# A change to a kernel

A Trainium2 kernel in Tile for eight cores. Each change is traced through the code before it is run; then its result is given, and at the end why.

## The inputs

From the reference program:

~~~python
kernel_name = 'mk_cond_resid_d2_seqx_r4_3406df'
~~~

The reference program's inputs, by name, type and shape, before any split over the cores:

~~~text
x: bfloat16 [8, 256, 512]
cond_2048: bfloat16 [8, 512]
L0_cond_W_emb: bfloat16 [512, 1024]
L0_cond_b_emb: bfloat16 [1024]
L0_cond_g_norm: bfloat16 [512]
L0_cond_W_qkv: bfloat16 [512, 1536]
L0_cond_g_q: bfloat16 [32]
L0_cond_g_k: bfloat16 [32]
L0_cond_W_out: bfloat16 [512, 512]
L1_cond_Wq: bfloat16 [16, 256, 16]
L1_cond_Wk: bfloat16 [16, 256, 16]
L1_cond_Wv: bfloat16 [16, 256, 16]
L1_cond_Wo: bfloat16 [256, 256]
~~~

## The kernel

This version passes the check below.

~~~python
from contextlib import ExitStack
from concourse import bass, mybir
from concourse.libnrt import (
    PhysicalAddress,
    get_dma_mask_from_physical,
    logical_to_physical_core_id,
)
BF = mybir.dt.bfloat16
F32 = mybir.dt.float32
ACT = mybir.ActivationFunctionType
OP = mybir.AluOpType
AX = mybir.AxisListType
ET = mybir.EngineType
CORES = 8
def input_shard_spec():
    b8 = ("core_a", "core_b", "hbm")
    return {"x": (b8, None, None), "cond_2048": (b8, None)}
def kernel(tc, ins, outs):
    nc = tc.nc
    out = outs[0]
    x, cond = ins["x"], ins["cond_2048"]
    with ExitStack() as st:
        P = st.enter_context(tc.sbuf_pool(name="sb", bufs=1))
        W = st.enter_context(tc.sbuf_pool(name="work", bufs=3))
        PS = st.enter_context(tc.psum_pool(name="ps", bufs=1))
        PQ = tc.psum_pool(name="pq", bufs=1)
        pqs = PQ.__enter__()
        def proj(c):
            return pqs.tile([128, 512], F32, name=f"proj{c}", tag=f"proj{c}", bufs=1)
        def pair(dtype=F32):
            n = 512 if dtype == F32 else 1024
            return PS.tile([128, n], dtype, name="pair", tag="pair", bufs=2)
        def av():
            return PS.tile([128, 512], F32, name="av", tag="av", bufs=1)
        def mix(dtype=F32):
            n = 512 if dtype == F32 else 1024
            return PS.tile([128, n], dtype, name="mix", tag="mix", bufs=1)
        every = P.tile([128, CORES, 1024], BF, name="every")
        osb = P.tile([128, 2, 2, 256], BF, name="osb")
        nc.scalar.preload_act_table_set("natural_log_exp_and_others")
        xs = P.tile([128, 2, 512], BF, name="xs")
        cst = P.tile([16, 128], BF, name="cst")
        cg = P.tile([2, 128], BF, name="cg")
        hrow = P.tile([1, 512], BF, name="hrow")
        wemb = P.tile([128, 4, 1024], BF, name="wemb")
        wqkv = P.tile([128, 4, 1536], BF, name="wqkv")
        wout = P.tile([128, 4, 512], BF, name="wout")
        w1 = P.tile([128, 2, 64], BF, name="w1")
        wo = P.tile([16, 16, 256], BF, name="wo")
        hbc = P.tile([128, 512], BF, name="hbc")
        ident = P.tile([128, 128], BF, name="ident")
        we = ins["L0_cond_W_emb"][:, :].rearrange("(c p) n -> p c n", p=128)
        wq = ins["L0_cond_W_qkv"][:, :].rearrange("(c p) n -> p c n", p=128)
        nc.gpsimd.memset(ident[:], 0.0)
        nc.gpsimd.affine_select(out=ident[:], in_=ident[:], compare_op=OP.not_equal, fill=1.0,
                                base=0, pattern=[[-1, 128]], channel_multiplier=1)
        nc.gpsimd.memset(w1[:], 0.0)
        with tc.manual_schedule(engines={ET.SP}):
            nc.sync.dma_start(out=xs[:, 0, :], in_=x[0, 0:128, :])
            nc.scalar.dma_start(out=xs[:, 1, :], in_=x[0, 128:256, :])
            nc.sync.dma_start(out=cst[0:4, :], in_=cond[:, :].rearrange("o (c p) -> (o c) p", p=128))
            nc.scalar.dma_start(out=cst[4:8, :], in_=ins["L0_cond_g_norm"][:].rearrange("(c p) -> c p", p=128))
            nc.scalar.dma_start(out=cst[8:16, :], in_=ins["L0_cond_b_emb"][:].rearrange("(c p) -> c p", p=128))
            for k in range(4):
                nc.sync.dma_start(out=wemb[:, k, :], in_=we[:, k, :])
            for hf in range(2):
                for i in range(2):
                    s = slice(i * 512 + hf * 256, i * 512 + hf * 256 + 256)
                    nc.sync.dma_start(out=wqkv[:, :, s], in_=wq[:, :, s])
                if hf == 0:
                    nc.sync.dma_start(out=wqkv[:, :, 1024:1536], in_=wq[:, :, 1024:1536])
            for i, n in enumerate("qkv"):
                d = (0, 32, 48)[i]
                nc.sync.dma_start(out=w1[:, :, d:d + 16], in_=ins["L1_cond_W" + n][1, :, :].rearrange("(c p) n -> p c n", p=128))
            nc.sync.dma_start(out=wout[:], in_=ins["L0_cond_W_out"][:, :].rearrange("(c p) n -> p c n", p=128))
            nc.sync.dma_start(out=wo[:], in_=ins["L1_cond_Wo"][:, :].rearrange("(g d) n -> d g n", d=16))
        nc.gpsimd.dma_start(out=hrow[:], in_=cond[:, :])
        for i, n in enumerate(("L0_cond_g_q", "L0_cond_g_k")):
            nc.gpsimd.dma_start(out=cg[i:i + 1, :].rearrange("o (r d) -> o r d", d=32),
                                in_=ins[n][:].rearrange("(o r d) -> o r d", o=1, r=1).broadcast_to([1, 4, 32]))
        warm = P.tile([128, 512], BF, name="warm")
        nc.vector.memset(warm[:], 0.0)
        eps = P.tile([128, 1], F32, name="eps")
        nc.vector.memset(eps[:], 1e-6)
        hsel = P.tile([128, 4], BF, name="hsel")
        nc.vector.memset(hsel[:], 0.0)
        for r in range(4):
            nc.vector.memset(hsel[32 * r:32 * r + 32, r:r + 1], 1.0 / 32)
        ones = P.tile([1, 128], BF, name="ones")
        nc.vector.memset(ones[:], 1.0)
        v = P.tile([128, 2, 16, 33], BF, name="v")
        nc.vector.memset(v[:, :, :, 32:33], 1.0)
        v1 = P.tile([128, 4, 17], BF, name="v1")
        nc.vector.memset(v1[:, :, 16:17], 1.0)
        qa = P.tile([128, 512], BF, name="qa")
        ka = P.tile([128, 512], BF, name="ka")
        nc.vector.memset(qa[:], 1.0)
        nc.vector.memset(ka[:], 0.0)
        ssq = P.tile([128, 2], F32, name="ssq")
        rstd = P.tile([128, 2], F32, name="rstd")
        lns = P.tile([128, 2], F32, name="lns")
        xn = P.tile([128, 2, 512], BF, name="xn")
        xT = P.tile([128, 4, 256], BF, name="xT")
        xm = P.tile([128, 4, 256], BF, name="xm")
        cc = P.tile([128, 8], F32, name="cc")
        ccol = P.tile([128, 4], BF, name="ccol")
        gcol = P.tile([128, 2], F32, name="gcol")
        gg = P.tile([128, 1], F32, name="gg")
        mod = P.tile([128, 8], F32, name="mod")
        amul = P.tile([128, 4], F32, name="amul")
        nbm = P.tile([128, 1], F32, name="nbm")
        b = P.tile([128, 512], F32, name="b")
        hmax = P.tile([128, 1], F32, name="hmax")
        pw = proj(0)
        def keep(n):
            for _ in range(n):
                nc.tensor.matmul(pw[:, 0:512], warm[:, 0:128], warm[:], start=True, stop=True)
        with tc.manual_schedule(engines={ET.PE, ET.Activation, ET.DVE}):
            keep(8)
            for t in range(2):
                junk = W.tile([128, 512], BF, name="junk")
                nc.scalar.activation(junk[:], xs[:, t, :], ACT.Square, accum_out=ssq[:, t:t + 1])
            nc.scalar.activation(lns[:], ssq[:], ACT.Ln, scale=1.0 / 512, bias=eps[:])
            nc.scalar.activation(rstd[:], lns[:], ACT.Exp, scale=-0.5)
            for t in range(2):
                nc.vector.tensor_scalar(xn[:, t, :], xs[:, t, :], rstd[:, t:t + 1], None, OP.mult)
            for h in range(2):
                pt = pair(BF)
                for i in range(2):
                    c = 2 * h + i
                    for t in range(2):
                        nc.tensor.transpose(pt[:, i * 256 + t * 128:i * 256 + (t + 1) * 128], xn[:, t, c * 128:(c + 1) * 128], ident[:])
                if h == 0:
                    nc.vector.tensor_copy(xT[:, 0:2, :].rearrange("p c q -> p (c q)"), pt[:, 0:512])
                else:
                    nc.scalar.copy(xT[:, 2:4, :].rearrange("p c q -> p (c q)"), pt[:, 0:512])
            pc = mix(BF)
            nc.tensor.transpose(pc[:, 0:8], cst[0:8, :], ident[0:8, 0:8])
            nc.vector.tensor_copy(ccol[:], pc[:, 0:4])
            nc.vector.tensor_copy(cc[:], pc[:, 0:8])
            ph = pair()
            nc.tensor.matmul(ph[:], ones[:], hrow[:], start=True, stop=True)
            pm = av()
            pmv = pm[:, 0:40].rearrange("p (c k) -> p c k", k=5)
            nc.tensor.matmul(pmv[:, :, 4], cst[:], ident[0:16, 8:16], start=True, stop=True)
            nc.scalar.copy(hbc[:], ph[:])
            pg = mix(BF)
            nc.tensor.transpose(pg[:, 0:2], cg[:], ident[0:2, 0:2])
            keep(2)
            for k in range(4):
                for c in range(8):
                    nc.tensor.matmul(pmv[:, c, k:k + 1], wemb[:, k, c * 128:(c + 1) * 128], ccol[:, k:k + 1],
                                     start=True, stop=True)
                keep((1, 1, 1, 4)[k])
            nc.vector.tensor_copy(gcol[:], pg[:, 0:2])
            nc.vector.tensor_tensor(gg[:], gcol[:, 0:1], gcol[:, 1:2], OP.mult)
            nc.vector.tensor_reduce(hmax[:], ph[:], AX.X, OP.max)
            nc.vector.tensor_scalar(nbm[:], hmax[:], 1.0, -1e30, OP.subtract, OP.mult)
            nc.vector.tensor_reduce(mod[:], pmv, AX.X, OP.add)
            nc.vector.scalar_tensor_tensor(amul[:], mod[:, 0:4], 1.0, cc[:, 4:8], OP.add, OP.mult)
            for c in range(4):
                if c == 2:
                    nc.scalar.activation(xm[:, c, :], xT[:, c, :], ACT.Identity, scale=amul[:, c:c + 1], bias=mod[:, 4 + c:5 + c])
                else:
                    nc.vector.tensor_scalar(xm[:, c, :], xT[:, c, :], amul[:, c:c + 1], mod[:, 4 + c:5 + c], OP.mult, OP.add)
        nc.gpsimd.tensor_scalar(b[:], hbc[:], 1.0, 1e30, OP.subtract, OP.mult)
        nc.gpsimd.tensor_copy(ka[32:33, :], b[32:33, :])
        b1 = P.tile([128, 512], BF, name="b1")
        b2 = P.tile([128, 512], BF, name="b2")
        r1 = P.tile([128, 512], F32, name="r1")
        nc.gpsimd.tensor_copy(b1[64:128, :], b[64:128, :])
        nc.gpsimd.tensor_tensor(ka[64:65, :], b[64:65, :], b1[64:65, :], OP.subtract)
        nc.gpsimd.tensor_tensor(r1[96:97, :], b[96:97, :], b1[96:97, :], OP.subtract)
        nc.gpsimd.tensor_copy(b2[96:97, :], r1[96:97, :])
        nc.gpsimd.tensor_tensor(ka[96:97, :], r1[96:97, :], b2[96:97, :], OP.subtract)
        for c in range(4):
            d = slice(c * 128, (c + 1) * 128)
            nc.gpsimd.tensor_tensor(wout[:, c, d], wout[:, c, d], ident[:], OP.add)
        woe = P.tile([16, 256], BF, name="woe")
        acc = P.tile([16, 8, 256], F32, name="acc")
        nc.gpsimd.tensor_tensor(acc[:], wo[:, 0:8, :], wo[:, 8:16, :], OP.add)
        nc.gpsimd.tensor_tensor(acc[:, 0:4], acc[:, 0:4], acc[:, 4:8], OP.add)
        nc.gpsimd.tensor_tensor(acc[:, 0:2], acc[:, 0:2], acc[:, 2:4], OP.add)
        nc.gpsimd.tensor_tensor(woe[:], acc[:, 0], acc[:, 1], OP.add)
        qk = P.tile([128, 4, 512], BF, name="qk")
        o = P.tile([128, 4, 2, 128], BF, name="o")
        live = {}
        def project(c):
            pq = live["pq", c] = proj(c)
            for i in range(2):
                for k in range(4):
                    nc.tensor.matmul(pq[:, i * 256:(i + 1) * 256],
                                     wqkv[:, k, i * 512 + c * 128:i * 512 + (c + 1) * 128], xm[:, k, :],
                                     start=(k == 0), stop=(k == 3))
        def evacuate(c):
            raw = live["raw", c] = W.tile([128, 512], F32, name="raw")
            nc.vector.tensor_copy(raw[:], live["pq", c][:])
        def square(c):
            sq = live["sq", c] = W.tile([128, 512], BF, name="sq")
            nc.scalar.activation(sq[:], live["raw", c][:], ACT.Square)
        def stats(*cs):
            n = len(cs)
            pss = mix()
            for i, c in enumerate(cs):
                for t in range(4):
                    d = i * 16 + t * 4
                    nc.tensor.matmul(pss[:, d:d + 4], live["sq", c][:, t * 128:(t + 1) * 128], hsel[:], start=True, stop=True)
            rs = W.tile([128, 16 * n], F32, name=f"rs{n}")
            nc.scalar.activation(rs[:], pss[:, 0:16 * n], ACT.Ln, bias=eps[:])
            nc.scalar.activation(rs[:], rs[:], ACT.Exp, scale=-0.5)
            for i, c in enumerate(cs):
                live["rs", c] = rs, i
            live["cs", cs[0]] = cs
        def split(c0):
            cs = live["cs", c0]
            n = len(cs)
            hi = W.tile([128, n, 4, 4, 1], BF, name=f"hi{n}")
            lo = W.tile([128, n, 4, 4, 1], BF, name=f"lo{n}")
            rv = live["rs", c0][0][:].rearrange("p (c t h o) -> p c t h o", c=n, t=4, o=1)
            nc.vector.tensor_copy(hi[:], rv)
            nc.vector.tensor_tensor(lo[:], rv, hi[:], OP.subtract)
            for i, c in enumerate(cs):
                live["hl", c] = hi[:, i], lo[:, i]
        def spread(c):
            pr = live["pr", c] = pair()
            for t in range(4):
                for n, part in enumerate(live["hl", c]):
                    for h in range(4):
                        nc.tensor.matmul(pr[32 * h:32 * h + 32, t * 128:(t + 1) * 128],
                                         part[:, t, h, :].broadcast_to([128, 32]), ident[:],
                                         start=(n == 0), stop=(n == 1))
        def normalize(c):
            raw, pr = live["raw", c], live["pr", c]
            nc.vector.scalar_tensor_tensor(qk[:, c, 0:256], raw[:, 0:256], gg[:], pr[:, 0:256], OP.mult, OP.mult)
            nc.vector.tensor_tensor(qk[:, c, 256:512], raw[:, 256:512], pr[:, 256:512], OP.mult)
        def values(t):
            pv = live["pv", t] = pair()
            for k in range(4):
                nc.tensor.matmul(pv[:], xm[:, k, t * 128:(t + 1) * 128], wqkv[:, k, 1024:1536],
                                 start=(k == 0), stop=(k == 3))
        def keep_values(t):
            nc.scalar.copy(v[:, t, :, 0:32], live["pv", t][:].rearrange("p (h d) -> p h d", d=32))
        def scores(c, p):
            S = big()
            Sv = S[:].rearrange("p (i j q) -> p i j q", i=2, j=2)
            for j in range(2):
                for i in range(2):
                    r = 2 * p + i
                    rr = slice(32 * r, 32 * r + 32)
                    nc.tensor.matmul(Sv[:, i, j, :], qk[rr, c, 256 + j * 128:256 + (j + 1) * 128], qk[rr, c, 0:256],
                                     start=True, stop=True)
            E = W.tile([128, 2, 2, 256], BF, name="E")
            nc.scalar.activation(E[:].rearrange("p i j q -> p (i j q)"), S[:], ACT.Exp, scale=32.0 ** -0.5)
            live["E", c, p] = E
        def weigh(c, p):
            E = live["E", c, p]
            if p == 0 and c:
                live["o", c] = av()
            pov = live["o", c][:, 0:264].rearrange("p (t h d) -> p t h d", t=2, h=4)
            for i in range(2):
                r = 2 * p + i
                for t in range(2):
                    for j in range(2):
                        nc.tensor.matmul(pov[:, t, r, :], E[:, i, j, t * 128:(t + 1) * 128], v[:, j, 4 * c + r, :],
                                         start=(j == 0), stop=(j == 1))
        def mean(c, lo, hi):
            n = hi - lo
            pov = live["o", c][:, 0:264].rearrange("p (t h d) -> p t h d", t=2, h=4)
            rz = W.tile([128, 2, n, 1], F32, name=f"rz{n}")
            nc.vector.reciprocal(rz[:], pov[:, :, lo:hi, 32:33])
            nc.vector.tensor_tensor(o[:, c, :, 32 * lo:32 * hi].rearrange("p t (h d) -> p t h d", h=n), pov[:, :, lo:hi, 0:32],
                                    rz[:].broadcast_to([128, 2, n, 32]), OP.mult)
        def filler(n):
            for i in range(n):
                nc.tensor.matmul(live["y"][i % 2][:, 0:256], warm[:, 0:128], warm[:, 0:256], start=False, stop=False)
        def filler_av(c, n):
            for i in range(n):
                nc.tensor.matmul(live["o", c][:, 264:512], warm[:, 0:128], warm[:, 0:248], start=True, stop=True)
        OG = P.tile([128, 4, 320], BF, name="OG")
        def turn(c):
            pt = mix()
            for t in range(2):
                nc.tensor.matmul(pt[:, t * 128:(t + 1) * 128], o[:, c, t, :], ident[:], start=True, stop=True)
            if c == 3:
                nc.scalar.copy(OG[:, c, 0:256], pt[:, 0:256])
                return
            to = nc.scalar.copy if c == 2 else nc.vector.tensor_copy
            for t in range(2):
                nc.tensor.matmul(pt[:, 256:320], o[:, c, t, :], w1[:, t, :], start=(t == 0), stop=(t == 1))
            to(OG[:, c, :], pt[:, 0:320])
        def compress(c):
            pg = mix()
            for t in range(2):
                nc.tensor.matmul(pg[:, 0:64], o[:, c, t, :], w1[:, t, :], start=(t == 0), stop=(t == 1))
            nc.vector.tensor_copy(OG[:, c, 256:320], pg[:, 0:64])
        def out_start():
            live["y"] = [pair(), pair()]
            for h in range(2):
                nc.tensor.matmul(live["y"][h][:], ident[:], xs[:, :, h * 256:h * 256 + 256], start=True, stop=False)
        def out_project(c, halves=(0, 1)):
            for h in halves:
                for t in range(2):
                    nc.tensor.matmul(live["y"][h][:, t * 256:(t + 1) * 256], OG[:, c, t * 128:(t + 1) * 128],
                                     wout[:, c, h * 256:h * 256 + 256], start=False, stop=False)
        with tc.manual_schedule(engines={ET.PE, ET.Activation, ET.DVE}):
            project(0)
            evacuate(0)
            square(0)
            project(1)
            evacuate(1)
            square(1)
            values(0)
            values(1)
            stats(0, 1)
            split(0)
            keep_values(0)
            keep_values(1)
            project(2)
            evacuate(2)
            square(2)
            spread(0)
            normalize(0)
            project(3)
            evacuate(3)
            stats(2)
            split(2)
        PQ.__exit__(None, None, None)
        PB = st.enter_context(tc.psum_pool(name="pb", bufs=1, reuse_waits="tile"))
        def big():
            return PB.tile([128, 1024], F32, name="big", tag="big", bufs=2)
        with tc.manual_schedule(engines={ET.PE, ET.Activation, ET.DVE}):
            scores(0, 0)
            square(3)
            spread(1)
            scores(0, 1)
            normalize(1)
            spread(2)
            normalize(2)
            live["o", 0] = av()
            stats(3)
            filler_av(0, 1)
            scores(1, 0)
            filler_av(0, 2)
            weigh(0, 0)
            filler_av(0, 4)
            split(3)
            scores(1, 1)
            weigh(0, 1)
            filler_av(0, 1)
            mean(0, 0, 4)
            spread(3)
            scores(2, 0)
            normalize(3)
            scores(2, 1)
            weigh(1, 0)
            weigh(1, 1)
            mean(1, 0, 4)
            turn(0)
            out_start()
            scores(3, 0)
            weigh(2, 0)
            scores(3, 1)
            weigh(2, 1)
            mean(2, 0, 4)
            out_project(0)
            turn(1)
            weigh(3, 0)
            S1 = [big(), big()]
            def p1_add(halves, lhs, rhs, start, stop):
                for h in halves:
                    nc.tensor.matmul(S1[h][0:48, 0:256], lhs, rhs[:, h * 256:h * 256 + 256], start=start, stop=stop)
            for t in range(2):
                p1_add((0,), w1[:, t, 0:48], xs[:, t, :], t == 0, False)
            weigh(3, 1)
            mean(3, 0, 4)
            turn(2)
            p1_add((0,), OG[:, 0, 256:304], wout[:, 0, :], False, False)
            for t in range(2):
                p1_add((1,), w1[:, t, 0:48], xs[:, t, :], t == 0, False)
            p1_add((1,), OG[:, 0, 256:304], wout[:, 0, :], False, False)
            p1_add((0, 1), OG[:, 1, 256:304], wout[:, 1, :], False, False)
            compress(3)
            for c in (2, 3):
                p1_add((0, 1), OG[:, c, 256:304], wout[:, c, :], False, c == 3)
            def put_q(h):
                nc.scalar.activation(qa[0:16, h * 256:h * 256 + 256], S1[h][0:16, 0:256], ACT.Copy, scale=0.25)
            def put_k(h):
                nc.vector.tensor_tensor(ka[0:16, h * 256:h * 256 + 256], S1[h][32:48, 0:256],
                                        hbc[0:16, h * 256:h * 256 + 256], OP.mult)
            put_q(0)
            put_k(1)
            turn(3)
            put_q(1)
            put_k(0)
            pv1 = av()
            for a in range(4):
                ss = slice(a * 128, (a + 1) * 128)
                for t in range(2):
                    nc.tensor.matmul(pv1[:, a * 16:(a + 1) * 16], xs[:, t, ss], w1[:, t, 48:64], start=(t == 0), stop=False)
                for c in range(4):
                    nc.tensor.matmul(pv1[:, a * 16:(a + 1) * 16], wout[:, c, ss], OG[:, c, 304:320], start=False, stop=(c == 3))
            nc.vector.tensor_copy(v1[:, :, 0:16], pv1[:, 0:64].rearrange("p (a d) -> p a d", d=16))
            E1 = [P.tile([128, 4, 256], BF, name=f"E1_{h}") for h in range(2)]
            hn = [P.tile([128, 2, 16], BF, name=f"hn{h}") for h in range(2)]
            hT = [P.tile([16, 256], BF, name=f"hT{h}") for h in range(2)]
            rz1 = [P.tile([128, 2, 1], F32, name=f"rz1_{h}") for h in range(2)]
            def scores1(h):
                for k in range(4):
                    nc.tensor.matmul(S1[h][:, k * 256:(k + 1) * 256], ka[0:97, k * 128:(k + 1) * 128],
                                     qa[0:97, h * 256:h * 256 + 256], start=True, stop=True)
                nc.scalar.activation(E1[h][:].rearrange("p k q -> p (k q)"), S1[h][:], ACT.Exp, bias=nbm[:])
            def filler_s(h, n):
                for _ in range(n):
                    nc.tensor.matmul(S1[h][:, 0:256], warm[:, 0:128], warm[:, 0:256], start=True, stop=True)
            def weigh1(h):
                po1 = av()
                po1v = po1[:, 0:34].rearrange("p (a d) -> p a d", d=17)
                for a in range(2):
                    for k in range(4):
                        nc.tensor.matmul(po1v[:, a, :], E1[h][:, k, a * 128:(a + 1) * 128], v1[:, k, :],
                                         start=(k == 0), stop=(k == 3))
                nc.vector.reciprocal(rz1[h][:], po1v[:, :, 16:17])
                nc.vector.tensor_tensor(hn[h][:], po1v[:, :, 0:16], rz1[h][:].broadcast_to([128, 2, 16]), OP.mult)
            def turn1(h):
                pht = mix(BF)
                for a in range(2):
                    nc.tensor.transpose(pht[0:16, a * 128:(a + 1) * 128], hn[h][:, a, :], ident[:])
                nc.vector.tensor_tensor(hT[h][:], pht[0:16, 0:256], hbc[0:16, h * 256:h * 256 + 256], OP.mult)
            def finish1(h):
                for e in range(2):
                    nc.tensor.matmul(live["y"][h][:, e * 256:(e + 1) * 256], woe[:, e * 128:(e + 1) * 128], hT[h][:],
                                     start=False, stop=(e == 1))
                nc.scalar.copy(osb[:, h].rearrange("p c s -> p (c s)"), live["y"][h][:])
            scores1(0)
            scores1(1)
            out_project(1)
            weigh1(0)
            out_project(2, (0,))
            out_project(3, (0,))
            turn1(0)
            weigh1(1)
            out_project(2, (1,))
            finish1(0)
            turn1(1)
            out_project(3, (1,))
            finish1(1)
        ov = out[:, :, :].rearrange("r (c p) (h s) -> p h r c s", p=128, h=2)
        ev = every[:].rearrange("p r (h c s) -> p h r c s", h=2, c=2)
        with tc.collective(replica_groups=[list(range(CORES))], shared_outs=[every[:]], sems=14) as cc_:
            for arm in tc.SwitchCoreId([ET.Pool, ET.SP, ET.Activation], n=512):
                rank = arm.logical % CORES
                root = logical_to_physical_core_id(arm.logical - rank, arm.node_id_4, trn_type="TRN2")
                if rank == 0:
                    cc_.wait_entry_barrier(synchronizes=[every[:]])
                    nc.sync.dma_start(out=ov[:, 0, 0], in_=osb[:, 0])
                    for h in range(2):
                        if h == 1:
                            nc.sync.dma_start(out=ov[:, 1, 0], in_=osb[:, 1])
                        for r in range(1, CORES):
                            src = logical_to_physical_core_id(arm.logical + r, arm.node_id_4, trn_type="TRN2")
                            lanes = bin(get_dma_mask_from_physical(src, root)).count("1")
                            cc_.wait_inc(cc_.sems[h * 7 + r - 1], lanes, acquire=[every[:, r, h * 512:(h + 1) * 512]])
                            eng = nc.scalar if r % 2 else nc.sync
                            eng.dma_start(out=ov[:, h, r], in_=ev[:, h, r])
                else:
                    pa = PhysicalAddress.from_phys(root, node_id=arm.node_id_4)
                    m = get_dma_mask_from_physical(arm.pa.phys, root)
                    for h in range(2):
                        cc_.remote_dma(every[:, rank, h * 512:(h + 1) * 512], osb[:, h].rearrange("p c s -> p (c s)"),
                                       remote_sem=cc_.sems[h * 7 + rank - 1],
                                       pid=pa.pnc, routing_id=pa.rid, dma_engine_mask=m)
~~~

## The check

Each version is built for the chip and then run in the instruction-level simulator with its race detector on. The run must end, and the outputs must be finite and agree with the reference within bounds. A version can fail by a data race, a semaphore race, a deadlock, NaN or inf, wrong values, a read of memory that it has not written, or a refusal by the build. The simulator fills memory that was never written with NaN and refuses most reads of bytes that still belong to an earlier tile. Tile gives a tile its slot at its first write; tiles of one tag take their slots in the order in which the code first writes them, while other ready work may be reordered; a deadlock over slots is found when the kernel is built. The race detector takes semaphore waits and drains, with what follows from them, as order. Queue order serves between TensorE's matmuls and transposes, except in the row-tile case below; on another engine it does not order a compute instruction's write after an earlier compute instruction's read, whatever the distance. It also counts as data races, when nothing orders them, two engines on one PSUM bank and 32-partition quadrant, reads included; two matmuls from different row tiles of one tiling mode into one bank and quadrant; and two Pool instructions in which different Q7 cores both read or both write the same 16 partitions, the cores being counted from each operand's start partition. A wait on an engine's compute instruction covers its earlier compute instructions. Most reads of SBUF or PSUM bytes last written under another tensor's name are refused, padding included.

## Change 1, to the kernel above

~~~diff
--- before.py
+++ after.py
@@ -14,7 +14,7 @@
 CORES = 8
 def input_shard_spec():
     b8 = ("core_a", "core_b", "hbm")
-    return {"x": (b8, None, None), "cond_2048": (b8, None)}
+    return {"x": (b8, None, None), "L0_cond_W_emb": (None, b8), "L0_cond_b_emb": (b8,)}
 def kernel(tc, ins, outs):
     nc = tc.nc
     out = outs[0]
@@ -39,30 +39,31 @@
         osb = P.tile([128, 2, 2, 256], BF, name="osb")
         nc.scalar.preload_act_table_set("natural_log_exp_and_others")
         xs = P.tile([128, 2, 512], BF, name="xs")
-        cst = P.tile([16, 128], BF, name="cst")
+        gn = P.tile([4, 128], BF, name="gn")
+        cond8 = P.tile([8, 512], BF, name="cond8")
+        brow = P.tile([1, 128], BF, name="brow")
         cg = P.tile([2, 128], BF, name="cg")
         hrow = P.tile([1, 512], BF, name="hrow")
-        wemb = P.tile([128, 4, 1024], BF, name="wemb")
+        wemb = P.tile([128, 4, 128], BF, name="wemb")
         wqkv = P.tile([128, 4, 1536], BF, name="wqkv")
         wout = P.tile([128, 4, 512], BF, name="wout")
         w1 = P.tile([128, 2, 64], BF, name="w1")
         wo = P.tile([16, 16, 256], BF, name="wo")
         hbc = P.tile([128, 512], BF, name="hbc")
         ident = P.tile([128, 128], BF, name="ident")
-        we = ins["L0_cond_W_emb"][:, :].rearrange("(c p) n -> p c n", p=128)
+        we = ins["L0_cond_W_emb"][:, :].rearrange("(p k) n -> p k n", k=4)
         wq = ins["L0_cond_W_qkv"][:, :].rearrange("(c p) n -> p c n", p=128)
         nc.gpsimd.memset(ident[:], 0.0)
         nc.gpsimd.affine_select(out=ident[:], in_=ident[:], compare_op=OP.not_equal, fill=1.0,
                                 base=0, pattern=[[-1, 128]], channel_multiplier=1)
         nc.gpsimd.memset(w1[:], 0.0)
         with tc.manual_schedule(engines={ET.SP}):
+            nc.sync.dma_start(out=wemb[:], in_=we)
+            nc.scalar.dma_start(out=cond8[:], in_=cond[:, :])
             nc.sync.dma_start(out=xs[:, 0, :], in_=x[0, 0:128, :])
-            nc.scalar.dma_start(out=xs[:, 1, :], in_=x[0, 128:256, :])
-            nc.sync.dma_start(out=cst[0:4, :], in_=cond[:, :].rearrange("o (c p) -> (o c) p", p=128))
-            nc.scalar.dma_start(out=cst[4:8, :], in_=ins["L0_cond_g_norm"][:].rearrange("(c p) -> c p", p=128))
-            nc.scalar.dma_start(out=cst[8:16, :], in_=ins["L0_cond_b_emb"][:].rearrange("(c p) -> c p", p=128))
-            for k in range(4):
-                nc.sync.dma_start(out=wemb[:, k, :], in_=we[:, k, :])
+            nc.scalar.dma_start(out=brow[:], in_=ins["L0_cond_b_emb"][:].rearrange("(o n) -> o n", o=1))
+            nc.sync.dma_start(out=xs[:, 1, :], in_=x[0, 128:256, :])
+            nc.scalar.dma_start(out=gn[:], in_=ins["L0_cond_g_norm"][:].rearrange("(c p) -> c p", p=128))
             for hf in range(2):
                 for i in range(2):
                     s = slice(i * 512 + hf * 256, i * 512 + hf * 256 + 256)
@@ -74,7 +75,8 @@
                 nc.sync.dma_start(out=w1[:, :, d:d + 16], in_=ins["L1_cond_W" + n][1, :, :].rearrange("(c p) n -> p c n", p=128))
             nc.sync.dma_start(out=wout[:], in_=ins["L0_cond_W_out"][:, :].rearrange("(c p) n -> p c n", p=128))
             nc.sync.dma_start(out=wo[:], in_=ins["L1_cond_Wo"][:, :].rearrange("(g d) n -> d g n", d=16))
-        nc.gpsimd.dma_start(out=hrow[:], in_=cond[:, :])
+        me = nc.gpsimd.partition_id()
+        nc.gpsimd.dma_start(out=hrow[:], in_=cond[bass.ds(me, 1), :])
         for i, n in enumerate(("L0_cond_g_q", "L0_cond_g_k")):
             nc.gpsimd.dma_start(out=cg[i:i + 1, :].rearrange("o (r d) -> o r d", d=32),
                                 in_=ins[n][:].rearrange("(o r d) -> o r d", o=1, r=1).broadcast_to([1, 4, 32]))
@@ -86,6 +88,8 @@
         nc.vector.memset(hsel[:], 0.0)
         for r in range(4):
             nc.vector.memset(hsel[32 * r:32 * r + 32, r:r + 1], 1.0 / 32)
+        ident32 = P.tile([8, 8], F32, name="ident32")
+        nc.vector.tensor_copy(ident32[:], ident[0:8, 0:8])
         ones = P.tile([1, 128], BF, name="ones")
         nc.vector.memset(ones[:], 1.0)
         v = P.tile([128, 2, 16, 33], BF, name="v")
@@ -102,8 +106,10 @@
         xn = P.tile([128, 2, 512], BF, name="xn")
         xT = P.tile([128, 4, 256], BF, name="xT")
         xm = P.tile([128, 4, 256], BF, name="xm")
-        cc = P.tile([128, 8], F32, name="cc")
-        ccol = P.tile([128, 4], BF, name="ccol")
+        cc = P.tile([128, 4], F32, name="cc")
+        embT = P.tile([128, 4, 8], BF, name="embT")
+        mine = P.tile([8, 128], F32, name="mine")
+        modr = P.tile([8, 128], F32, name="modr")
         gcol = P.tile([128, 2], F32, name="gcol")
         gg = P.tile([128, 1], F32, name="gg")
         mod = P.tile([128, 8], F32, name="mod")
@@ -116,7 +122,20 @@
             for _ in range(n):
                 nc.tensor.matmul(pw[:, 0:512], warm[:, 0:128], warm[:], start=True, stop=True)
         with tc.manual_schedule(engines={ET.PE, ET.Activation, ET.DVE}):
-            keep(8)
+            keep(5)
+            pc = mix(BF)
+            for k in range(4):
+                nc.tensor.transpose(pc[:, k * 8:(k + 1) * 8], cond8[:, k::4], ident[0:8, 0:8])
+            nc.vector.tensor_copy(embT[:].rearrange("p k b -> p (k b)"), pc[:, 0:32])
+            pm = av()
+            nc.tensor.matmul(pm[0:8, 0:128], ones[:, 0:8], brow[:], start=True, stop=False)
+            for k in range(4):
+                nc.tensor.matmul(pm[0:8, 0:128], embT[:, k, :], wemb[:, k, :], start=False, stop=(k == 3))
+            nc.vector.tensor_copy(mine[:], pm[0:8, 0:128])
+        with tc.collective(replica_groups=[list(range(CORES))], shared_outs=[modr[:]], sems=1) as ca:
+            inc = ca.remote_dma_broadcast_einops(modr[:], mine[:], remote_sem=ca.sems[0], rearrange="R S n -> S R n")
+            ca.wait_inc(ca.sems[0], inc, acquire=[modr[:]])
+        with tc.manual_schedule(engines={ET.PE, ET.Activation, ET.DVE}):
             for t in range(2):
                 junk = W.tile([128, 512], BF, name="junk")
                 nc.scalar.activation(junk[:], xs[:, t, :], ACT.Square, accum_out=ssq[:, t:t + 1])
@@ -124,6 +143,10 @@
             nc.scalar.activation(rstd[:], lns[:], ACT.Exp, scale=-0.5)
             for t in range(2):
                 nc.vector.tensor_scalar(xn[:, t, :], xs[:, t, :], rstd[:, t:t + 1], None, OP.mult)
+            pn = mix(BF)
+            nc.tensor.transpose(pn[:, 0:4], gn[:], ident[0:4, 0:4])
+            nc.vector.tensor_copy(cc[:], pn[:, 0:4])
+            keep(4)
             for h in range(2):
                 pt = pair(BF)
                 for i in range(2):
@@ -134,35 +157,26 @@
                     nc.vector.tensor_copy(xT[:, 0:2, :].rearrange("p c q -> p (c q)"), pt[:, 0:512])
                 else:
                     nc.scalar.copy(xT[:, 2:4, :].rearrange("p c q -> p (c q)"), pt[:, 0:512])
-            pc = mix(BF)
-            nc.tensor.transpose(pc[:, 0:8], cst[0:8, :], ident[0:8, 0:8])
-            nc.vector.tensor_copy(ccol[:], pc[:, 0:4])
-            nc.vector.tensor_copy(cc[:], pc[:, 0:8])
             ph = pair()
             nc.tensor.matmul(ph[:], ones[:], hrow[:], start=True, stop=True)
+            nc.scalar.copy(hbc[:], ph[:])
+            keep(4)
             pm = av()
-            pmv = pm[:, 0:40].rearrange("p (c k) -> p c k", k=5)
-            nc.tensor.matmul(pmv[:, :, 4], cst[:], ident[0:16, 8:16], start=True, stop=True)
-            nc.scalar.copy(hbc[:], ph[:])
-            pg = mix(BF)
-            nc.tensor.transpose(pg[:, 0:2], cg[:], ident[0:2, 0:2])
-            keep(2)
-            for k in range(4):
-                for c in range(8):
-                    nc.tensor.matmul(pmv[:, c, k:k + 1], wemb[:, k, c * 128:(c + 1) * 128], ccol[:, k:k + 1],
-                                     start=True, stop=True)
-                keep((1, 1, 1, 4)[k])
-            nc.vector.tensor_copy(gcol[:], pg[:, 0:2])
-            nc.vector.tensor_tensor(gg[:], gcol[:, 0:1], gcol[:, 1:2], OP.mult)
-            nc.vector.tensor_reduce(hmax[:], ph[:], AX.X, OP.max)
-            nc.vector.tensor_scalar(nbm[:], hmax[:], 1.0, -1e30, OP.subtract, OP.mult)
-            nc.vector.tensor_reduce(mod[:], pmv, AX.X, OP.add)
-            nc.vector.scalar_tensor_tensor(amul[:], mod[:, 0:4], 1.0, cc[:, 4:8], OP.add, OP.mult)
+            nc.tensor.matmul(pm[:, 0:8], modr[:], ident32[:], start=True, stop=True)
+            keep(4)
+            nc.vector.tensor_copy(mod[:], pm[:, 0:8])
+            nc.vector.scalar_tensor_tensor(amul[:], pm[:, 0:4], 1.0, cc[:], OP.add, OP.mult)
             for c in range(4):
                 if c == 2:
                     nc.scalar.activation(xm[:, c, :], xT[:, c, :], ACT.Identity, scale=amul[:, c:c + 1], bias=mod[:, 4 + c:5 + c])
                 else:
                     nc.vector.tensor_scalar(xm[:, c, :], xT[:, c, :], amul[:, c:c + 1], mod[:, 4 + c:5 + c], OP.mult, OP.add)
+            pg = mix(BF)
+            nc.tensor.transpose(pg[:, 0:2], cg[:], ident[0:2, 0:2])
+            nc.vector.tensor_copy(gcol[:], pg[:, 0:2])
+            nc.vector.tensor_reduce(hmax[:], hbc[:], AX.X, OP.max)
+            nc.vector.tensor_scalar(nbm[:], hmax[:], 1.0, -1e30, OP.subtract, OP.mult)
+            nc.vector.tensor_tensor(gg[:], gcol[:, 0:1], gcol[:, 1:2], OP.mult)
         nc.gpsimd.tensor_scalar(b[:], hbc[:], 1.0, 1e30, OP.subtract, OP.mult)
         nc.gpsimd.tensor_copy(ka[32:33, :], b[32:33, :])
         b1 = P.tile([128, 512], BF, name="b1")
~~~

### Trace

**Step 1. The hunks in order.**
- `input_shard_spec`: `cond_2048` is no longer sharded. `L0_cond_W_emb` is split on its columns and `L0_cond_b_emb` on its only axis.
- Tiles: `cst` becomes `gn` [4,128], `cond8` [8,512] and `brow` [1,128]. `wemb` shrinks to [128,4,128], and `we` becomes `"(p k) n -> p k n"`.
- Loads are reordered, and `xs[:, 1, :]` moves to SP.
- `hrow` is read at row `me`, on Pool.
- `ident32` [8,8] F32 is new. `cc` becomes [128,4]. `ccol` goes, and `embT`, `mine` and `modr` arrive.
- Block one now holds `keep(5)`, four transposes into `mix`, five matmuls into `av`, and a copy to `mine`.
- A collective `ca` with one semaphore moves `mine` to `modr`.
- Block two has `pn` (tag mix), `ph` (pair), a new `pm` (av), and `pg` (mix) at the end. `hmax` is now taken from `hbc`.

**Step 2. Shapes after the new sharding.** Do the loads still fit?
- The old view `cond[:, :].rearrange("o (c p) -> (o c) p", p=128)` filled 4 rows, so a shard was [1,512]. The whole tensor is [8,512], which matches `cond8`.
- The old `wemb` took 1024 columns. A shard has 128, so `we` is [128,4,128].
- The bias shard has 128 elements, which fits `brow`.
- `gn` takes 512 elements as 4×128.

All four agree. Every removed `cst` use is gone from the body, as is every `ccol` use.

**Step 3. Contraction order.** `we[p,k,n]` is row 4p+k. Do the transposed columns match?
- k=0: `cond8[:, 0::4]` gives columns 0, 4, …, 508, so partition p holds column 4p.
- k=1 gives 4p+1, and k=3 gives 3, 7, …, 511, so 4p+3.
- Each is [8,128] in and [128,8] out, at `pc` columns 0:8, 8:16, 16:24 and 24:32.

The outputs are bf16 with unit step and even length, starting at bytes 0, 16, 32 and 48. Every pair is therefore an aligned word, which is the case in which the Trainium skill's PSUM page has each element land at its own address. Each transpose also clears the bank's bits, but nothing accumulates there. `embT[:, k, :]` is then column block k, matched with `wemb[:, k, :]`.

**Step 4. The embedding sum.** The opener `ones[:, 0:8]` by `brow` has K=1 and writes [8,128] with start=True. Four K=128 matmuls follow with start=False on the same columns. The group opens once, and no other matmul targets that bank between them, since `keep` writes `pw`. Every row b gets the bias plus cond[b]·W for this core's 128 columns. `ones` is memset on DVE and is ordered by data. `mine` is a full [8,128] F32 copy.

**Step 5. The exchange.** Sender S holds `mine[R, n]` for batch R. Receiver R needs row S of `modr` to be sender S's row R.
- The string is `"R S n -> S R n"`. With R as receiver and S as sender, the destination over all cores is [R,S,n] and the source is [S,R,n].
- With the two names swapped, the string describes the same exchange of core axis and row axis.
- Core 0 gets `modr[0]` = its own row 0, `modr[3]` = core 3's row 0, and `modr[7]` = core 7's row 0. Core 7 gets row 7 of each.

All 8 rows are covered. The body of `remote_dma_broadcast_einops` is not printed, so its entry wait and its inclusion of the sender itself cannot be checked here.

**Step 6. Semaphores.** Could the wait be met by a partial count or by the later collective?
- `inc` is the helper's returned total and is waited on once, with `acquire=[modr[:]]`, so the printed count is not hand-made.
- The later collective opens 14 semaphores. Its sends depend on `osb`, which follows from `xm`, which needs `modr` complete on that sender.
- A fast sender may still reach a slow root. That sender's `modr` needed only the root's send, not the root's wait.

The separation then rests on the second collective's entry barrier and semaphore allocation. Root calls `wait_entry_barrier` itself, but the sender side is inside the helper. No printed line shows a shared number, so a residual risk stays.

**Step 7. Can the cores wait in a ring?** Each core's send needs `cond8`, `wemb`, `brow`, `ident` and `ones`, all local. The wait follows the send in code. PE goes on to the `xn` transposes and `keep(4)` without `modr`; only the second `pm` matmul needs it. `hrow` and `cg` loads may sit before or after Pool's wait, and peers need neither. No cycle appears.

**Step 8. Slots.**
- mix (1 buffer): `pc`, `pn`, `pg`, then `stats`. `pc`, `pn` and `pg` are each read by DVE before the next first write, in code order on DVE.
- av (1): the first `pm` is read into `mine`, and the second is written afterwards. It is read by `mod` and `amul`, then `av()` for `live["o", 0]`.
- pair (2): `pt`, `pt`, `ph`. `ph` waits for the DVE copy of `xT[:, 0:2]`, which precedes it.
- proj0: the last `keep` comes before `project(0)`.

No writer waits on a later reader.

**Step 9. Returning the modulation.** `matmul(pm[:, 0:8], modr[:], ident32[:])` has K=8 and both operands F32. The output is `pm[p,s] = modr[s,p]`, which is element s·128+p. That is the old `mod[:, c]` indexing: 0:4 scale, 4:8 shift. `ident32` is fully written on DVE from `ident`. `scalar_tensor_tensor` takes `pm[:, 0:4]` from PSUM and `cc` from SBUF, so one PSUM tensor input, which is legal. `cc` is written in full from `pn[:, 0:4]`, and the [4,128] transpose has even length 4.

**Step 10. Row selection.** `hrow` reads `cond[bass.ds(me, 1), :]` from DRAM. Does `me` name the same shard as `x`? The output stage stores rank r = `arm.logical % CORES` at out row r, so shard order follows the logical number in the passing version. `partition_id()` is not printed. With eight cores the natural value is 0 to 7 in that order. A mismatch would give wrong masks.

**Step 11. Late statistics.** `hmax` reduces `hbc`, the bf16 copy of `ph`. `ph` is 1.0 times bf16 values, so the copy loses nothing. `hbc` is read by Pool and DVE and only ACT writes it. `gg` is written before `normalize(0)`, and `nbm` before `scores1`.

**Step 12. Weighing.** Indexing, slots, operand rules and accumulation groups hold in the printed lines. The riskiest new access is the remote write into `modr`, closed by `ca.wait_inc(ca.sems[0], inc, acquire=[modr[:]])`. What remains is unseen: the helper's barrier between the two collectives, and the numbering of `me`. The forecast is a pass, with a semaphore or ordering complaint as the next likeliest result.

Verdict before the run: it passes the check (chance of passing: 77 in 100).

### Result

The version passed the check.

## Why change 1 passed

A near version read memory that it had not written, or went out of bounds:

~~~text
concourse.bass_interp.WorkerFailure: Worker process crashed during simulation: 2 (exit code 1), 8 (exit code 1)
Worker 2 raised RuntimeError: Attempt to read data for sbuf tensor hbc_120 (id: 19) accessed memory that's uninitialized
(The other workers' errors are in this exception's `raised`, and on stderr.)
~~~

From that version to this one:

~~~diff
--- before.py
+++ after.py
@@ -158,4 +158,7 @@
                 else:
                     nc.scalar.copy(xT[:, 2:4, :].rearrange("p c q -> p (c q)"), pt[:, 0:512])
+            ph = pair()
+            nc.tensor.matmul(ph[:], ones[:], hrow[:], start=True, stop=True)
+            nc.scalar.copy(hbc[:], ph[:])
             keep(4)
             pm = av()
@@ -172,4 +175,6 @@
             nc.tensor.transpose(pg[:, 0:2], cg[:], ident[0:2, 0:2])
             nc.vector.tensor_copy(gcol[:], pg[:, 0:2])
+            nc.vector.tensor_reduce(hmax[:], hbc[:], AX.X, OP.max)
+            nc.vector.tensor_scalar(nbm[:], hmax[:], 1.0, -1e30, OP.subtract, OP.mult)
             nc.vector.tensor_tensor(gg[:], gcol[:, 0:1], gcol[:, 1:2], OP.mult)
         nc.gpsimd.tensor_scalar(b[:], hbc[:], 1.0, 1e30, OP.subtract, OP.mult)
@@ -320,9 +325,4 @@
             square(1)
             values(0)
-            ph = pair()
-            nc.tensor.matmul(ph[:], ones[:], hrow[:], start=True, stop=True)
-            nc.vector.tensor_copy(hbc[:], ph[:])
-            nc.vector.tensor_reduce(hmax[:], hbc[:], AX.X, OP.max)
-            nc.vector.tensor_scalar(nbm[:], hmax[:], 1.0, -1e30, OP.subtract, OP.mult)
             values(1)
             stats(0, 1)
~~~

The place most easily broken is the hint mask `hbc`. Its consumer `nc.gpsimd.tensor_scalar(b[:], hbc[:], 1.0, 1e30, OP.subtract, OP.mult)` stands between the two manual blocks. In this version `nc.scalar.copy(hbc[:], ph[:])` comes earlier in the code, inside the block before it. The Pool read therefore has a writer in the access history to wait for, and so does the `hmax` reduction, which stands inside that block after the copy.

The near version wrote `hbc` only after `values(0)`, by `nc.vector.tensor_copy(hbc[:], ph[:])`, later in the code than the Pool read. No earlier write existed for that read to depend on. Its message says "sbuf tensor hbc_120" was "uninitialized". It names no instruction, but the Pool read is the only read of `hbc` that stands before the write in that version's code. Moving the matmul and copy up removes the failure. The deciding rule comes from the language's dependency tracking: a read waits for writes traced before it, and the simulator refuses unwritten bytes.

The exchange holds as well. `ca.wait_inc(ca.sems[0], inc, acquire=[modr[:]])` makes the matmul reading `modr` wait for all eight pushes, 2 each, 16 in all.

On a chip. No chip run of this version is shown, and a pass in the simulator leaves that open.

The trace in hindsight. The forecast was right. Step 11 came closest: it names `hbc`'s writer and readers, but never checks that the write precedes the Pool read in the code, which decides the near version. Step 7 is false at "Pool's wait": by default `wait_inc` executes nothing and holds no engine; later users of `modr` wait. The absence of a cycle still holds. Steps 5 and 6 rested on the unprinted helper body, and step 10 guessed the numbering behind `me`. The pass settles for the simulator that the row exchange and the row selection give right values and that the two collectives raise no semaphore race.

To carry over. When a change moves the write of a tile that a line between two scheduled blocks reads, check that the write still comes before that read in the code.
